# A change to a kernel

A Trainium2 kernel in Tile. Each change is traced through the code before it is run; then its result is given, and at the end why.

## The inputs

From the reference program:

~~~python
kernel_name = 'mk_conv_preact_d1_conv_nchw256_8b64b0'
def setup_inputs(seed: int = 0):
    np.random.seed(seed)
    _w = jnp.asarray
    def _rec_inputs():
        import jax
        import jax.numpy as jnp
        _gk = jax.random.key(seed)
        x = 7.22e-05 + 1 * jax.random.normal(jax.random.fold_in(_gk, 1), (32, 256, 32, 32), jnp.float32)
        return x
    x = _rec_inputs()
    def _L0_conv_setup():
        import jax, jax.numpy as jnp
        import numpy as np
        N_HEADS = 8
        EMBED_C = 256
        OUT_C = 256
        MASK_CENTER = True
        def _to_multihead(t):
            B, C, S = t.shape
            return jnp.transpose(t.reshape(B, N_HEADS, C // N_HEADS, S), (0, 1, 3, 2))
        key = jax.random.key(seed)
        ks = jax.random.split(key, 5)
        B, C, H, W = (32, 256, 32, 32)
        x = jax.random.normal(ks[0], (B, C, H, W), dtype=jnp.float32)
        s = 1.0 / np.sqrt(C)
        q_w = jax.random.normal(ks[1], (EMBED_C, C), dtype=jnp.float32) * s
        q_b = jax.random.normal(ks[2], (EMBED_C,), dtype=jnp.float32) * s
        kv_w = jax.random.normal(ks[3], (EMBED_C + OUT_C, C), dtype=jnp.float32) * s
        kv_b = jax.random.normal(ks[4], (EMBED_C + OUT_C,), dtype=jnp.float32) * s
        return {'x': x, 'q_w': q_w, 'q_b': q_b, 'kv_w': kv_w, 'kv_b': kv_b}
    _L0_conv_all = _L0_conv_setup()
    _L0_conv_in = {k: v for k, v in _L0_conv_all.items() if k in ('q_w', 'q_b', 'kv_w', 'kv_b', )}
    del _L0_conv_all
    return {
        "x": x,
        "L0_conv_q_w": _L0_conv_in["q_w"],
        "L0_conv_q_b": _L0_conv_in["q_b"],
        "L0_conv_kv_w": _L0_conv_in["kv_w"],
        "L0_conv_kv_b": _L0_conv_in["kv_b"],
    }
~~~

## The kernel

This version passes the check below. Parts that the changes do not touch are left out, as marked.

~~~python
import math
from contextlib import ExitStack
import concourse.bass as bass
import concourse.tile as tile
from concourse import mybir
from concourse.masks import make_identity
from concourse._compat import with_exitstack
F32 = mybir.dt.float32
I32 = mybir.dt.int32
AF = mybir.ActivationFunctionType
ALU = mybir.AluOpType
AX = mybir.AxisListType
ENG = mybir.EngineType
PSUM = bass.MemoryType.PSUM
P = 128
HD = 32
CPG = 8
HALF = 512
MASKED = -10000.0
LOWEST = -1.0e30
SUM_MIN = 1.0e-20
SUM_MAX = 1.0e20
HALFBANK = HALF // 2
ROW = 64
# ... lines 25 to 34 left out
):
    nc = tc.nc
    B, C, H, W = x.shape
    S = H * W
    NG = C // P
    NB = S // P
    NH = S // HALF
    BPH = HALF // P
    SCALE = 1.0 / math.sqrt(HD)
    const = ctx.enter_context(tc.tile_pool(name="const", bufs=1))
    x_in = x.rearrange("b (g p) h w -> b p g (h w)", p=P)
    x_out = out.rearrange("b (g p) h w -> b p g (h w)", p=P)
    ident = const.tile([P, P], F32, name="ident")
    make_identity(nc, ident)
    ones = const.tile([P, 1], F32, name="ones")
    nc.gpsimd.memset(ones, 1.0)
    power = const.tile([P, NG], F32, name="power")
    nc.gpsimd.memset(power, -0.5)
    pick = const.tile([P, HD], F32, name="pick")
    nc.gpsimd.memset(pick, 1.0)
    avg = const.tile([P, P // CPG, CPG], F32, name="avg")
# ... lines 56 to 59 left out
    )
    nc.gpsimd.affine_select(
        out=avg, in_=avg, pattern=[[CPG, P // CPG], [0, CPG]],
        compare_op=ALU.is_ge, fill=0.0, base=CPG - 1, channel_multiplier=-1,
    )
    avg = avg.rearrange("p a b -> p (a b)")
    in_range = const.tile([P, ROW + 1], F32, name="in_range")
    nc.gpsimd.memset(in_range, 1.0)
    eps = const.tile([P, 1], F32, name="eps")
    nc.gpsimd.memset(eps, 1e-5)
    wT = const.tile([P, NG, 3 * C], F32, name="wT")
    qk_bias = const.tile([P, 2, NG], F32, name="qk_bias")
    v_bias_col = const.tile([P, NG], F32, name="v_bias_col")
    def unshifted():
        live = {}
        bank_free = tc.alloc_semaphore("bank_free")
        xpool = tc.alloc_tile_pool(name="xpool", bufs=4)
        def load(b):
            live["x", b] = xpool.tile([P, NG, S], F32, tag="x", name=f"x_{b}")
            for g in range(NG):
                nc.sync.dma_start(out=live["x", b][:, g, :], in_=x_in[b, :, g, :])
        load(0)
        work = tc.alloc_tile_pool(name="work", bufs=2)
        qkpool = tc.alloc_tile_pool(name="qkpool", bufs=3)
        epool = tc.alloc_tile_pool(name="epool", bufs=3)
        small = tc.alloc_tile_pool(name="small", bufs=2)
        dram = tc.alloc_tile_pool(name="dram", bufs=2, space=bass.MemoryType.DRAM)
        ps_s = tc.alloc_tile_pool(name="ps_s", bufs=3, space=PSUM)
        ps_o = tc.alloc_tile_pool(name="ps_o", bufs=1, space=PSUM)
        ps_m = tc.alloc_tile_pool(name="ps_m", bufs=1, space=PSUM)
        pools = [xpool, work, qkpool, epool, small, dram, ps_s, ps_o, ps_m]
        def misc(name):
            return ps_m.tile([P, HALF], F32, tag="misc", name=name)
        def load_weights():
            for n, w in enumerate((q_w, kv_w[0:C], kv_w[C : 2 * C])):
                live["wn", n] = epool.tile([P, 4, HALFBANK], F32, tag="eh", bufs=4, name=f"wn_{n}")[:, :NG, :C]
                nc.sync.dma_start(out=live["wn", n], in_=w.rearrange("(o p) c -> p o c", p=P))
            nc.sync.dma_start(out=qk_bias[:, 0, :], in_=q_b.rearrange("(g p) -> p g", p=P))
            nc.sync.dma_start(out=qk_bias[:, 1, :], in_=kv_b[0:C].rearrange("(g p) -> p g", p=P))
            nc.sync.dma_start(out=v_bias_col, in_=kv_b[C : 2 * C].rearrange("(g p) -> p g", p=P))
        def turn_weights(n):
            wn = live["wn", n]
            pt = ps_s.tile([P, 2, HALF], F32, tag="sT", name=f"wt_{n}")
            for cc in range(NG):
                for o in range(NG):
                    nc.tensor.transpose(pt[:, cc, o * P : (o + 1) * P], wn[:, o, cc * P : (cc + 1) * P], ident)
            nc.scalar.copy(wT[:, :, n * C : (n + 1) * C], pt[:, :, :C])
        def keep_busy(n):
            pt = ps_s.tile([P, 2, HALF], F32, tag="sT", name="busy")
            for _ in range(n):
                nc.tensor.matmul(pt[:, 0, :P], lhsT=ident, rhs=ident, start=True, stop=True)
        def spare(name):
            live["turn"] = live.get("turn", -1) + 1
            if live["turn"] in (1, 3, 5):
                return ps_o.tile([P, HALF], F32, tag="acc", name=name)
            return misc(name)
        def product(out, lhsT, rhs, start=True, stop=True):
            for c in range(P // HD):
                part = slice(HD * c, HD * (c + 1))
                nc.tensor.matmul(
                    out[part], lhsT=lhsT[:, part], rhs=rhs, start=start, stop=stop, skip_group_check=True
                )
        def norm_channels(b, g):
            if g == 0:
                live["mv", b] = small.tile([P, NG, 2], F32, tag="mv", name=f"mv_{b}")
            st = small.tile([P, NH, 6], F32, tag="st", name=f"st_{b}_{g}")
            for c in range(NH):
                nc.vector.bn_stats(st[:, c, :], live["x", b][:, g, c * HALF : (c + 1) * HALF])
            nc.vector.bn_aggr(live["mv", b][:, g, :], st)
        def norm_mean(b):
            mv = live["mv", b]
            pm = misc(f"pm_{b}")
            product(pm[:, :NG], avg, mv[:, :, 0])
            mean = small.tile([P, NG], F32, tag="mean", name=f"mean_{b}")
            nc.scalar.activation(mean, pm[:, :NG], AF.Identity, scale=-1.0)
            live["minus_mean", b] = mean
        def norm_deviation(b):
            mv, minus_mean = live["mv", b], live["minus_mean", b]
            dev = small.tile([P, NG], F32, tag="dev", name=f"dev_{b}")
            nc.vector.tensor_add(dev, mv[:, :, 0], minus_mean)
            nc.vector.tensor_mul(dev, dev, dev)
            nc.vector.tensor_add(dev, dev, mv[:, :, 1])
            live["dev", b] = dev
        def norm_variance(b):
            pv = misc(f"pv_{b}")
            product(pv[:, :NG], avg, live.pop(("dev", b)))
            rstd = small.tile([P, NG], F32, tag="rstd", name=f"rstd_{b}")
            nc.scalar.activation(rstd, pv[:, :NG], AF.Identity, bias=eps)
            live["rstd", b] = rstd
        def norm_rstd(b):
            rstd = live["rstd", b]
            nc.gpsimd.tensor_tensor(rstd, rstd, power, ALU.pow)
            live["shift", b] = small.tile([P, NG], F32, tag="shift", name=f"shift_{b}")
            nc.gpsimd.tensor_tensor(live["shift", b], live["minus_mean", b], rstd, ALU.mult)
        def norm_apply(b, hf, g):
            if (hf, g) == (0, 0):
                live["xn", b] = work.tile([P, NG, S], F32, tag="xn", name=f"xn_{b}")
            cols = slice(hf * HALF, (hf + 1) * HALF)
            xn, xt = live["xn", b][:, g, cols], live["x", b][:, g, cols]
            rstd = live["rstd", b][:, g : g + 1]
            if b == 0:
                nc.vector.tensor_scalar(xn, xt, live["minus_mean", b][:, g : g + 1], rstd, ALU.add, ALU.mult)
            else:
                nc.scalar.activation(xn, xt, AF.Identity, bias=live["shift", b][:, g : g + 1], scale=rstd)
        def project_qk(b, g, n, hf):
            key = ("qk"[n], b, g)
            if hf == 0:
                live[key] = qkpool.tile([P, S], F32, tag="qk"[n], name=f"{'qk'[n]}_{b}_{g}")
# ... lines 168 to 177 left out
        def project_v(b, n):
            if n == 0:
                live["v", b] = work.tile([P, NB, C], F32, tag="v", name=f"v_{b}")
            pp = spare(f"ppv_{b}_{n}").rearrange("p (s c) -> p s c", c=C)
            for s in range(2):
                for cc in range(NG):
                    product(
                        pp[:, s, :], live["xn", b][:, cc, (2 * n + s) * P : (2 * n + s + 1) * P],
                        wT[:, cc, 2 * C : 3 * C], start=cc == 0, stop=cc == NG - 1,
                    )
            nc.scalar.copy(live["v", b][:, 2 * n : 2 * n + 2, :], pp)
        def projections(b):
            qk = [[lambda g=g, hf=hf, n=n: project_qk(b, g, n, hf) for n in range(2)] for g in range(NG) for hf in range(NH)]
            v = [lambda n=n: project_v(b, n) for n in range(NB // 2)]
            return qk[0] + v[:1] + qk[1][:1] + v[1:2] + qk[1][1:] + qk[2] + v[2:] + qk[3]
        def piece(g, hf, k, part=None):
            d = k - hf * BPH
            if d == 1:
                blocks = [(k, slice(P, HALF), slice(P, HALF)), (k + 2, slice(0, P), slice(3 * P, HALF))]
            elif d == 2:
                blocks = [(k, slice(0, HALFBANK), slice(HALFBANK, HALF))]
            elif part is not None:
                blocks = [(k, slice(0, HALFBANK), slice(part * HALFBANK, (part + 1) * HALFBANK))]
            else:
                blocks = [(k, slice(0, HALF), slice(0, HALF))]
            return g, hf, k, part, tuple(blocks)
        def scores_of(pc, pair, j, n=0):
            b, (g, hf, k, part, blocks) = pc
            rows = slice(HD * j, HD * (j + 1))
            kb, cols, of = blocks[n]
            return nc.tensor.matmul(
                pair[:, cols], lhsT=live["k", b, g][rows, kb * P : (kb + 1) * P],
                rhs=live["q", b, g][rows, hf * HALF + of.start : hf * HALF + of.stop],
                start=True, stop=True, skip_group_check=True,
            )
        def mask(pc, e):
            g, hf, k, part, blocks = pc
            if k < hf * BPH:
                return
            n = len(blocks)
            diagonal = e[:, :, : n * P].rearrange("p j (n q) -> p j n q", q=P)
            nc.gpsimd.affine_select(
                out=diagonal, in_=diagonal, pattern=[[0, 4], [0, n], [1, P]],
                compare_op=ALU.is_gt, fill=0.0, base=0, channel_multiplier=-1,
            )
            if k == 0:
                nc.gpsimd.memset(e[0:1, :, 0:1], 1.0)
        def scores(b, full, half):
            tag = "e0" if full[2] == 0 else "e"
            name = f"{b}_{full[0]}_{full[1]}_{full[2]}"
            e = epool.tile([P, 4, HALF], F32, tag=tag, bufs=4 if tag == "e0" else 3, name=f"{tag}_{name}")
            eh = epool.tile([P, 4, HALFBANK], F32, tag="eh", bufs=4, name=f"eh_{name}")
            pairs = [ps_s.tile([P, 2, HALF], F32, tag="sT", name=f"sT_{name}_{a}") for a in range(3)]
            short = pairs[2].rearrange("p bank (n q) -> p bank n q", n=2)
            first = [scores_of((b, half), short[:, j % 2, 1, :], j) for j in (2, 3)]
            for n in range(len(full[4])):
                for j in range(4):
                    scores_of((b, full), pairs[j // 2][:, j % 2, :], j, n)
            for ins in first:
                ins.then_inc(bank_free, 1)
                tc.no_tile_sem_insts.add(ins.ins.name)
            live["free"] = live.get("free", 0) + len(first)
            wait = nc.tensor.wait_ge(bank_free, live["free"])
            for ins in first:
                tc.declare_no_dep(wait.ins, ins.ins, reason="the semaphore orders them")
            for j in range(2):
                lo = scores_of((b, half), short[:, j, 0, :], j)
                for ins in first:
                    tc.declare_no_dep(lo.ins, ins.ins, reason="the semaphore orders them")
            for a in range(3):
                if a == 2:
                    exp = nc.scalar.activation(eh.rearrange("p (n bank) q -> p bank n q", n=2), short, AF.Exp)
                else:
                    nc.scalar.activation(e[:, 2 * a : 2 * a + 2, :], pairs[a], AF.Exp)
            for ins in first:
                tc.add_to_no_dep_group(f"first_{name}", ins.ins)
                tc.add_to_no_dep_group("first", ins.ins)
            tc.declare_no_dep(exp.ins, group=f"first_{name}", reason="through the last two products")
            tc.declare_fence(exp.ins, group=f"first_{name}")
            mask(full, e)
            mask(half, eh)
            live["e", b, full], live["e", b, half] = e, eh
        def values(b, pc, summed=True):
            g, hf, k, part, blocks = pc
            first, last = k == 0, k == hf * BPH + (1 if hf == 0 else 2)
            e = live.pop(("e", b, pc)) if summed else live["e", b, pc]
            if first:
                live["acc"] = ps_o.tile([P, HALF], F32, tag="acc", name=f"acc_{b}_{g}_{hf}")
                live["sum", b, g, hf] = e
            acc, total = live["acc"], live["sum", b, g, hf]
            for kb, cols, of in blocks:
                for j in range(4):
                    h = 4 * g + j
                    nc.tensor.matmul(
                        acc[HD * j : HD * (j + 1), of], lhsT=live["v", b][:, kb, h * HD : (h + 1) * HD],
                        rhs=e[:, j, cols], start=first, stop=last, skip_group_check=True,
                    )
                if not first and summed:
                    nc.vector.tensor_add(total[:, :, of], total[:, :, of], e[:, :, cols])
            if last:
                num = work.tile([P, HALF], F32, tag="num", bufs=8, name=f"num_{b}_{g}_{hf}")
                nc.scalar.copy(num, acc)
                live["num", b, NH * g + hf] = num
        def fold(b, n, rows):
            total = live["sum", b, *divmod(n, NH)]
            if (n, rows) == (1, HD):
                nc.gpsimd.drain()
            nc.gpsimd.dma_start(out=total[:rows], in_=total[rows : 2 * rows], accum_op=ALU.add)
        def stack(b, n):
            if n == 0:
                live["folded", b] = work.tile([P, 4, HALF], F32, tag="folded", bufs=1, name=f"folded_{b}")
            total = live.pop(("sum", b, *divmod(n, NH)))
            nc.sync.dma_start(out=live["folded", b][n * HD : (n + 1) * HD], in_=total[:HD])
        def sum_folded(b, heads):
            if heads.start == 0:
                live["rows", b] = small.tile([P, ROW], F32, tag="rows", name=f"rows_{b}")
            for j in heads:
                turned = small.tile([P, HALF], F32, tag="den", name=f"turned_{b}_{j}")
                nc.vector.transpose(turned, live["folded", b][:, j, :])
                nc.vector.tensor_reduce(
                    live["rows", b][:, j * HALF // HD : (j + 1) * HALF // HD],
                    turned.rearrange("p (k r) -> p k r", r=HD), AX.X, ALU.add,
                )
        def sum_keys(pd, e, cols, of, start=True, stop=True):
            for j in range(4):
                nc.tensor.matmul(
                    pd[HD * j : HD * (j + 1), of], lhsT=pick, rhs=e[:, j, cols],
                    start=start, stop=stop, skip_group_check=True,
                )
        def sum_piece(b, pc, start=False, stop=False):
            if start:
                live["pd", b] = misc(f"pd_{b}")
            e = live.pop(("e", b, pc))
            for kb, cols, of in pc[4]:
                sum_keys(live["pd", b], e, cols, of, start, stop)
        def sum_total(b):
            sum_keys(
                live["pd", b], live["sum", b, NG - 1, NH - 1], slice(0, HALF), slice(0, HALF), False, False
            )
        def sums(b, g, hf):
            n = NH * g + hf
            den = small.tile([P, HALF], F32, tag="den", name=f"den_{b}_{n}")
            if (b, n) == (B - 1, 3):
                pd = live["pd", b]
            else:
                pd = misc(f"pd_{b}_{n}")
                sum_keys(pd, live.pop(("sum", b, g, hf)), slice(0, HALF), slice(0, HALF))
            if n >= 2:
                most = small.tile([P, 1], F32, tag="most", name=f"most_{n}")
                nc.scalar.activation(den, pd, AF.Identity, accum_out=most)
                live["most", n], live["den", n] = most, pd if n == 3 else den
                return
            nc.scalar.copy(den, pd)
            if n == 0:
                live["sums", b] = dram.tile([4, 4, HALF], F32, tag="sums", name=f"sums_{b}")
            nc.sync.dma_start(out=live["sums", b][n], in_=den[::HD, :])
        def spread_rows(t):
            return t.rearrange("n j (r c) -> (n j r) c", c=ROW)
        def gather(b, ns):
            if ns.start == 0:
                live["rows", b] = small.tile([P, ROW], F32, tag="rows", name=f"rows_{b}")
            part = slice(ns.start * HD, ns.stop * HD)
            nc.sync.dma_start(out=live["rows", b][part], in_=spread_rows(live["sums", b])[part])
        def check_sums(b, ns):
            part = slice(ns.start * HD, ns.stop * HD)
            rows, ok = live["rows", b][part], in_range[part, :ROW]
            nc.vector.scalar_tensor_tensor(ok, rows, SUM_MIN, ok, ALU.is_ge, ALU.mult)
            nc.vector.scalar_tensor_tensor(ok, rows, SUM_MAX, ok, ALU.is_le, ALU.mult)
        def invert(b, ns):
            part = slice(ns.start * HD, ns.stop * HD)
            inv = small.tile([P, ROW], F32, tag="inv", name=f"inv_{b}_{ns.start}")
            nc.vector.reciprocal(inv[part], live["rows", b][part])
            live["inv", b] = dram.tile([4, 4, HALF], F32, tag="inv", name=f"inverses_{b}_{ns.start}")
            if b == B - 1:
                nc.sync.dma_start(out=spread_rows(live["inv", b])[part], in_=inv[part])
            else:
                turned = small.tile([P, ROW], F32, tag="inv_turned", name=f"inv_turned_{b}")
                nc.vector.transpose(turned, inv)
                for n in ns:
                    nc.sync.dma_start(
                        out=live["inv", b][n].rearrange("(a j) (m c) -> (j m) a c", a=2, c=HD),
                        in_=turned[n * HD : (n + 1) * HD].rearrange("p (a c) -> p a c", a=2),
                    )
            for n in ns:
                nc.sync.dma_start(
                    out=inverses(b, n),
                    in_=live["inv", b][n].unsqueeze(1).broadcast_to([4, HD, HALF]),
                )
        def inverses(b, n):
            if b < B - 1:
                live["rb", b, n] = work.tile([P, HALF], F32, tag="rb", bufs=4, name=f"rb_{b}_{n}")
            else:
                if n == 0:
                    live["rb_last"] = work.tile([P, 4, HALF], F32, tag="folded", bufs=1, name="rb_last")
                live["rb", b, n] = live["rb_last"][:, n, :]
            return live["rb", b, n]
        def finish(b, n, within=slice(0, HALF)):
            g, hf = divmod(n, NH)
            cols = slice(hf * HALF + within.start, hf * HALF + within.stop)
            num, rb, xt = live["num", b, n], live["rb", b, n][:, within], live["x", b]
            nc.vector.tensor_mul(rb, num[:, within], rb)
            nc.vector.scalar_tensor_tensor(rb, rb, v_bias_col[:, g : g + 1], xt[:, g, cols], ALU.add, ALU.add)
            if cols.start == 0:
                nc.vector.tensor_copy(rb[:, 0:1], xt[:, g, 0:1])
            nc.sync.dma_start(out=x_out[b, :, g, cols], in_=rb)
        def quotient_aside(b, n, within=slice(0, HALF)):
            g, hf = divmod(n, NH)
            cols = slice(hf * HALF + within.start, hf * HALF + within.stop)
            num, rb = live["num", b, n], live["rb", b, n][:, within]
            nc.gpsimd.tensor_tensor(rb, num[:, within], rb, ALU.mult)
            nc.gpsimd.tensor_tensor(rb, rb, live["x", b][:, g, cols], ALU.add)
        def out_aside(b, n, within=slice(0, HALF)):
            g, hf = divmod(n, NH)
            cols = slice(hf * HALF + within.start, hf * HALF + within.stop)
            rb = live["rb", b, n][:, within]
            nc.scalar.activation(rb, rb, AF.Identity, bias=v_bias_col[:, g : g + 1])
            if cols.start == 0:
                nc.scalar.copy(rb[:, 0:1], live["x", b][:, g, 0:1])
            nc.sync.dma_start(out=x_out[b, :, g, cols], in_=rb)
        def check_here(n, ok):
            least = small.tile([P, 1], F32, tag="least", name=f"least_{n}")
            junk = small.tile([P, HALF], F32, tag="den", name=f"junk_{n}")
            nc.vector.tensor_scalar(junk, live["den", n], SUM_MIN, 1.0, ALU.is_ge, ALU.min, accum_out=least)
            nc.vector.scalar_tensor_tensor(ok, live["most", n], SUM_MAX, least, ALU.is_le, ALU.mult)
        def invert_here(b, n, within):
            nc.vector.reciprocal(live["rb", b, n][:, within], live["den", n][:, within])
        def end_last(b):
            worst = const.tile([P, 1], F32, name="worst")
            ok = const.tile([P, 1], F32, name="ok")
            nc.vector.tensor_reduce(worst, in_range, AX.X, ALU.min)
            both = [slice(c * HALFBANK, (c + 1) * HALFBANK) for c in range(2)]
            inverses(b, 3)
            invert_here(b, 3, both[0])
            quotient_aside(b, 3, both[0])
            check_here(3, ok)
            invert_here(b, 3, both[1])
            pc = ps_o.tile([P, HALF], F32, tag="acc", name="pc")
            nc.tensor.matmul(pc[0:1, 0:1], lhsT=worst, rhs=ok, start=True, stop=True)
            outside = const.tile([1, 1], I32, name="outside")
            nc.vector.tensor_scalar(outside, pc[0:1, 0:1], -1.0, float(P), ALU.mult, ALU.add)
            out_aside(b, 3, both[0])
            finish(b, 3, both[1])
            return outside
        visits, products = [], []
        for g in range(NG):
            f = [[piece(g, 0, k) for k in range(3)], [piece(g, 1, k) for k in range(7)]]
# ... lines 424 to 432 left out
        N = len(visits)
        at, after = {}, {}
        def when(i, f, where=at):
            where.setdefault(i, []).append(f)
        def prepare(b, whens):
            for n, f in zip(whens, [
                lambda: norm_channels(b, 0), lambda: norm_channels(b, 1), lambda: norm_mean(b),
                lambda: norm_deviation(b), lambda: norm_variance(b), lambda: norm_rstd(b),
            ] + [lambda hf=hf, g=g: norm_apply(b, hf, g) for hf in range(NH) for g in range(NG)]):
                if n is None:
                    f()
                else:
                    when(n, f, after)
        PROJECT = (-5, -4, -3, -2, -1, 0, 1, 2, 3, 4, 5, 6)
        PREPARE = (-16, -15, -9, -9, -8, -8, -7, -6, -5, -3)
        SUMS = (3, 7, 9, 13)
        FINISH = ((N + 13, N + 13, N + 14, N + 15), (N + 9, N + 9, N + 10, N + 10))
        every = range(4)
        with tc.manual_schedule(engines={ENG.PE, ENG.Activation, ENG.DVE, ENG.Pool}):
            load_weights()
            if B > 1:
                load(1)
            junk = small.tile([P, 1], F32, tag="most", name="junk")
# ... lines 456 to 473 left out
            for n, f in zip((None, None, None, 0, 0, 0) + PROJECT[6:], units):
                if n is None:
                    f()
                else:
                    when(n, f)
            if B > 1:
                prepare(1, (None, None, 0, 1, 2, 2, 3, 4, 5, 7))
            for b in range(B):
                first, last, late = b * N, b == B - 1, b == B - 2
                if b >= 1:
                    for n, f in zip(PROJECT if not last else PROJECT[:-1] + (8,), projections(b)):
                        when(first + n, f)
                if b >= 2:
                    when(max(first - 2 * N + 6, 0), lambda b=b: load(b))
                    prepare(b, [first + n for n in PREPARE])
                for n in every:
                    v = first + (N if last and n == 3 else SUMS[n])
                    if last:
                        when(v, lambda b=b, n=n: sums(b, *divmod(n, NH)), after)
                    else:
                        when(v, lambda b=b, n=n: fold(b, n, 2 * HD), after)
                        when(v + 2, lambda b=b, n=n: fold(b, n, HD), after)
                        when(v + 4, lambda b=b, n=n: stack(b, n))
                if not last:
                    when(first + N + 6, lambda b=b: sum_folded(b, every[:2]), after)
                    when(first + N + 7, lambda b=b: sum_folded(b, every[2:]), after)
                    when(first + N + 8, lambda b=b: check_sums(b, every))
                    when(first + N + 8, lambda b=b: invert(b, every))
                    for n in every:
                        when(first + FINISH[late][n], lambda b=b, n=n: finish(b, n), at if FINISH[late][n] == N + 10 else after)
                else:
                    for n in every[:2]:
                        when(first + N - 5 + n, lambda b=b, n=n: gather(b, every[n : n + 1]))
                        when(first + N - 4 + n, lambda b=b, n=n: check_sums(b, every[n : n + 1]))
                        when(first + N - 4 + n, lambda b=b, n=n: invert(b, every[n : n + 1]))
                        when(first + N - 2 + 2 * n, lambda b=b, n=n: quotient_aside(b, n), after)
                        when(first + N - 1 + n, lambda b=b, n=n: out_aside(b, n), after)
                    when(first + N - 2, lambda b=b: check_here(2, in_range[:, ROW : ROW + 1]))
                    when(first + N - 2, lambda b=b: inverses(b, 2))
                    when(first + N - 2, lambda b=b: invert_here(b, 2, slice(0, HALF)))
                    when(first + N, lambda b=b: finish(b, 2))
            for i in range(B * N + 1):
                if i < B * N:
                    scores(i // N, *visits[i % N])
                for f in at.pop(i, ()):
                    f()
                for n, pc in enumerate(products[(i - 1) % N] if i else ()):
                    values((i - 1) // N, pc, i < B * N - 2)
                    if i == B * N:
                        sum_piece(B - 1, pc, stop=n == 1)
                        if n == 0:
                            sum_total(B - 1)
                if i == B * N - 1:
                    for n, pc in enumerate(products[N - 2] + products[N - 3]):
                        sum_piece(B - 1, pc, start=n == 0)
                for f in after.pop(i, ()):
                    f()
            assert not at and not after
            outside = end_last(B - 1)
        for p in reversed(pools):
# ... lines 534 to 538 left out
    def shifted():
        with ExitStack() as inner:
            pool = inner.enter_context(tc.tile_pool(name="g_pool", bufs=1))
            rows = inner.enter_context(tc.tile_pool(name="g_rows", bufs=2))
            ps_a = inner.enter_context(tc.tile_pool(name="g_ps_a", bufs=2, space=PSUM))
            ps_b = inner.enter_context(tc.tile_pool(name="g_ps_b", bufs=2, space=PSUM))
            ps_c = inner.enter_context(tc.tile_pool(name="g_ps_c", bufs=2, space=PSUM))
            v_bias = pool.tile([P, C], F32, name="v_bias")
            nc.sync.dma_start(out=v_bias, in_=kv_b[C : 2 * C].rearrange("(o c) -> o c", o=1).broadcast_to([P, C]))
            masked_bias = pool.tile([P, 1], F32, name="masked_bias")
            nc.gpsimd.memset(masked_bias, MASKED)
            hidden_i = pool.tile([P, NB], I32, name="hidden_i")
            nc.gpsimd.iota(hidden_i, pattern=[[-P, NB]], base=S, channel_multiplier=-1)
            hidden = pool.tile([P, NB], F32, name="hidden")
            nc.vector.tensor_copy(hidden, hidden_i)
            mask = pool.tile([P, P], F32, name="mask")
# ... lines 555 to 559 left out
            with tc.For_i(0, B, 1) as b:
                xt = pool.tile([P, NG, S], F32, name="g_x")
                nc.sync.dma_start(out=xt, in_=x_in[bass.ds(b, 1)].rearrange("o p g s -> p (o g) s"))
                mv = rows.tile([P, NG, 2], F32, name="g_mv")
                for g in range(NG):
                    st = rows.tile([P, NH, 6], F32, name="g_st")
# ... lines 566 to 568 left out
                pm = ps_c.tile([P, HALF], F32, tag="c", name="g_pm")
                nc.tensor.matmul(pm[:, :NG], lhsT=avg, rhs=mv[:, :, 0], start=True, stop=True)
                mean = rows.tile([P, NG], F32, name="g_mean")
                nc.vector.tensor_copy(mean, pm[:, :NG])
                dev = rows.tile([P, NG], F32, name="g_dev")
# ... lines 574 to 576 left out
                pv = ps_c.tile([P, HALF], F32, tag="c", name="g_pv")
                nc.tensor.matmul(pv[:, :NG], lhsT=avg, rhs=dev, start=True, stop=True)
                rstd = rows.tile([P, NG], F32, name="g_rstd")
                nc.vector.tensor_scalar_add(rstd, pv[:, :NG], 1e-5)
                nc.gpsimd.tensor_tensor(rstd, rstd, power, ALU.pow)
                xn = pool.tile([P, NG, S], F32, name="g_xn")
# ... lines 583 to 586 left out
                v = pool.tile([P, NB, C], F32, name="g_v")
                for k in range(NB):
                    pp = ps_c.tile([P, HALF], F32, tag="c", name="g_ppv")
# ... lines 590 to 595 left out
                y = pool.tile([P, NG, S], F32, name="g_y")
                for g in range(NG):
                    qk = []
                    for n in range(2):
                        t = pool.tile([P, S], F32, name=f"g_{'qk'[n]}")
                        for hf in range(NH):
                            pp = ps_c.tile([P, HALF], F32, tag="c", name="g_pp")
# ... lines 603 to 613 left out
                    for i in range(NB):
                        n_k = (i + 1) * P
                        acc = ps_c.tile([P, HALF], F32, tag="c", name="g_acc")
                        for j in range(4):
                            part = slice(HD * j, HD * (j + 1))
                            h = 4 * g + j
                            sc = ps_a.tile([P, S], F32, tag="sc", name="g_sc")
# ... lines 621 to 628 left out
                            shift = rows.tile([P, 1], F32, name="g_shift")
                            nc.vector.tensor_reduce(shift, sc[:, :n_k], AX.X, ALU.max)
                            nc.vector.tensor_scalar(shift, shift, -1.0, -MASKED, ALU.mult, ALU.min)
                            rest = rows.tile([P, 1], F32, name="g_rest")
                            nc.scalar.activation(rest, shift, AF.Exp, bias=masked_bias)
                            nc.vector.tensor_mul(rest, rest, hidden[:, i : i + 1])
                            e = rows.tile([P, S], F32, name="g_e")
                            total = rows.tile([P, 1], F32, name="g_total")
# ... lines 637 to 640 left out
                            eT = rows.tile([P, NB, P], F32, name="g_eT")
                            for k in range(i + 1):
                                pt = ps_b.tile([P, P], F32, tag="pt", name="g_pt")
# ... lines 644 to 657 left out
_INS = ["x", "L0_conv_q_w", "L0_conv_q_b", "L0_conv_kv_w", "L0_conv_kv_b"]
def kernel(**inputs):
# ... lines 660 to 666 left out
    for name in _INS:
        a = _np.ascontiguousarray(inputs[name])
        arrays[f"in_{name}_dram"] = a
        args.append(nc.dram_tensor(f"in_{name}_dram", a.shape, _mybir.dt.from_np(a.dtype), kind="ExternalInput").ap())
    shape = inputs["x"].shape
    args.append(nc.dram_tensor("out_0_dram", shape, _mybir.dt.float32, kind="ExternalOutput").ap())
# ... lines 673 to 677 left out
~~~

## The check

Each version is built for the chip and then run in the instruction-level simulator with its race detector on. The run must end, and the outputs must be finite and agree with the reference within bounds. A version can fail by a data race, a semaphore race, a deadlock, NaN or inf, wrong values, a read of memory that it has not written, or a refusal by the build. The simulator fills memory that was never written with NaN and refuses most reads of bytes that still belong to an earlier tile. Tile gives a tile its slot at its first write; tiles of one tag take their slots in the order in which the code first writes them, while other ready work may be reordered; a deadlock over slots is found when the kernel is built.

## Change 1, to the kernel above

~~~diff
--- before.py
+++ after.py
@@ -63,7 +63,7 @@
         compare_op=ALU.is_ge, fill=0.0, base=CPG - 1, channel_multiplier=-1,
     )
     avg = avg.rearrange("p a b -> p (a b)")
-    in_range = const.tile([P, ROW + 1], F32, name="in_range")
+    in_range = const.tile([P, ROW], F32, name="in_range")
     nc.gpsimd.memset(in_range, 1.0)
     eps = const.tile([P, 1], F32, name="eps")
     nc.gpsimd.memset(eps, 1e-5)
@@ -210,18 +210,18 @@
                 rhs=live["q", b, g][rows, hf * HALF + of.start : hf * HALF + of.stop],
                 start=True, stop=True, skip_group_check=True,
             )
-        def mask(pc, e):
+        def mask(pc, e, heads=slice(0, 4)):
             g, hf, k, part, blocks = pc
             if k < hf * BPH:
                 return
             n = len(blocks)
-            diagonal = e[:, :, : n * P].rearrange("p j (n q) -> p j n q", q=P)
+            diagonal = e[:, heads, : n * P].rearrange("p j (n q) -> p j n q", q=P)
             nc.gpsimd.affine_select(
-                out=diagonal, in_=diagonal, pattern=[[0, 4], [0, n], [1, P]],
+                out=diagonal, in_=diagonal, pattern=[[0, heads.stop - heads.start], [0, n], [1, P]],
                 compare_op=ALU.is_gt, fill=0.0, base=0, channel_multiplier=-1,
             )
             if k == 0:
-                nc.gpsimd.memset(e[0:1, :, 0:1], 1.0)
+                nc.gpsimd.memset(e[0:1, heads, 0:1], 1.0)
         def scores(b, full, half):
             tag = "e0" if full[2] == 0 else "e"
             name = f"{b}_{full[0]}_{full[1]}_{full[2]}"
@@ -229,10 +229,12 @@
             eh = epool.tile([P, 4, HALFBANK], F32, tag="eh", bufs=4, name=f"eh_{name}")
             pairs = [ps_s.tile([P, 2, HALF], F32, tag="sT", name=f"sT_{name}_{a}") for a in range(3)]
             short = pairs[2].rearrange("p bank (n q) -> p bank n q", n=2)
-            first = [scores_of((b, half), short[:, j % 2, 1, :], j) for j in (2, 3)]
+            last = b == B - 1 and full[:2] == (NG - 1, NH - 1) and half[2] == NB - 2
+            first = [] if last else [scores_of((b, half), short[:, j % 2, 1, :], j) for j in (2, 3)]
             for n in range(len(full[4])):
                 for j in range(4):
                     scores_of((b, full), pairs[j // 2][:, j % 2, :], j, n)
+                first = first or [scores_of((b, half), short[:, j % 2, 1, :], j) for j in (2, 3)]
             for ins in first:
                 ins.then_inc(bank_free, 1)
                 tc.no_tile_sem_insts.add(ins.ins.name)
@@ -254,17 +256,18 @@
                 tc.add_to_no_dep_group("first", ins.ins)
             tc.declare_no_dep(exp.ins, group=f"first_{name}", reason="through the last two products")
             tc.declare_fence(exp.ins, group=f"first_{name}")
-            mask(full, e)
+            for heads in (range(2), range(2, 4)) if last else (range(4),):
+                mask(full, e, slice(heads.start, heads.stop))
             mask(half, eh)
             live["e", b, full], live["e", b, half] = e, eh
         def values(b, pc, summed=True):
             g, hf, k, part, blocks = pc
             first, last = k == 0, k == hf * BPH + (1 if hf == 0 else 2)
-            e = live.pop(("e", b, pc)) if summed else live["e", b, pc]
+            e = live.pop(("e", b, pc))
             if first:
                 live["acc"] = ps_o.tile([P, HALF], F32, tag="acc", name=f"acc_{b}_{g}_{hf}")
                 live["sum", b, g, hf] = e
-            acc, total = live["acc"], live["sum", b, g, hf]
+            acc = live["acc"]
             for kb, cols, of in blocks:
                 for j in range(4):
                     h = 4 * g + j
@@ -273,8 +276,11 @@
                         rhs=e[:, j, cols], start=first, stop=last, skip_group_check=True,
                     )
                 if not first and summed:
+                    total = live["sum", b, g, hf]
                     nc.vector.tensor_add(total[:, :, of], total[:, :, of], e[:, :, cols])
-            if last:
+            if last and (b, g, hf) == (B - 1, NG - 1, NH - 1):
+                live["num", b, NH * g + hf] = acc
+            elif last:
                 num = work.tile([P, HALF], F32, tag="num", bufs=8, name=f"num_{b}_{g}_{hf}")
                 nc.scalar.copy(num, acc)
                 live["num", b, NH * g + hf] = num
@@ -304,64 +310,38 @@
                     pd[HD * j : HD * (j + 1), of], lhsT=pick, rhs=e[:, j, cols],
                     start=start, stop=stop, skip_group_check=True,
                 )
-        def sum_piece(b, pc, start=False, stop=False):
-            if start:
-                live["pd", b] = misc(f"pd_{b}")
-            e = live.pop(("e", b, pc))
+        def sum_piece(b, pc, stop=False):
+            e = live["e", b, pc]
             for kb, cols, of in pc[4]:
-                sum_keys(live["pd", b], e, cols, of, start, stop)
-        def sum_total(b):
-            sum_keys(
-                live["pd", b], live["sum", b, NG - 1, NH - 1], slice(0, HALF), slice(0, HALF), False, False
-            )
-        def sums(b, g, hf):
-            n = NH * g + hf
-            den = small.tile([P, HALF], F32, tag="den", name=f"den_{b}_{n}")
-            if (b, n) == (B - 1, 3):
-                pd = live["pd", b]
+                sum_keys(live["den", 3], e, cols, of, False, stop)
+        def sums(b, n):
+            pd = misc(f"pd_{b}_{n}")
+            sum_keys(pd, live.pop(("sum", b, *divmod(n, NH))), slice(0, HALF), slice(0, HALF), True, n < 3)
+            if n == 3:
+                live["den", n] = pd
             else:
-                pd = misc(f"pd_{b}_{n}")
-                sum_keys(pd, live.pop(("sum", b, g, hf)), slice(0, HALF), slice(0, HALF))
-            if n >= 2:
-                most = small.tile([P, 1], F32, tag="most", name=f"most_{n}")
-                nc.scalar.activation(den, pd, AF.Identity, accum_out=most)
-                live["most", n], live["den", n] = most, pd if n == 3 else den
-                return
-            nc.scalar.copy(den, pd)
-            if n == 0:
-                live["sums", b] = dram.tile([4, 4, HALF], F32, tag="sums", name=f"sums_{b}")
-            nc.sync.dma_start(out=live["sums", b][n], in_=den[::HD, :])
-        def spread_rows(t):
-            return t.rearrange("n j (r c) -> (n j r) c", c=ROW)
-        def gather(b, ns):
-            if ns.start == 0:
-                live["rows", b] = small.tile([P, ROW], F32, tag="rows", name=f"rows_{b}")
-            part = slice(ns.start * HD, ns.stop * HD)
-            nc.sync.dma_start(out=live["rows", b][part], in_=spread_rows(live["sums", b])[part])
-        def check_sums(b, ns):
-            part = slice(ns.start * HD, ns.stop * HD)
-            rows, ok = live["rows", b][part], in_range[part, :ROW]
+                live["den", n] = small.tile([P, HALF], F32, tag="den", name=f"den_{b}_{n}")
+                nc.scalar.copy(live["den", n], pd)
+        def check_sums(rows):
+            ok = in_range[:, : rows.shape[1]]
             nc.vector.scalar_tensor_tensor(ok, rows, SUM_MIN, ok, ALU.is_ge, ALU.mult)
             nc.vector.scalar_tensor_tensor(ok, rows, SUM_MAX, ok, ALU.is_le, ALU.mult)
-        def invert(b, ns):
-            part = slice(ns.start * HD, ns.stop * HD)
-            inv = small.tile([P, ROW], F32, tag="inv", name=f"inv_{b}_{ns.start}")
-            nc.vector.reciprocal(inv[part], live["rows", b][part])
-            live["inv", b] = dram.tile([4, 4, HALF], F32, tag="inv", name=f"inverses_{b}_{ns.start}")
-            if b == B - 1:
-                nc.sync.dma_start(out=spread_rows(live["inv", b])[part], in_=inv[part])
-            else:
-                turned = small.tile([P, ROW], F32, tag="inv_turned", name=f"inv_turned_{b}")
-                nc.vector.transpose(turned, inv)
-                for n in ns:
-                    nc.sync.dma_start(
-                        out=live["inv", b][n].rearrange("(a j) (m c) -> (j m) a c", a=2, c=HD),
-                        in_=turned[n * HD : (n + 1) * HD].rearrange("p (a c) -> p a c", a=2),
-                    )
-            for n in ns:
+        def invert(b):
+            rows = live["rows", b]
+            check_sums(rows)
+            inv = small.tile([P, ROW], F32, tag="inv", name=f"inv_{b}")
+            nc.vector.reciprocal(inv, rows)
+            turned = small.tile([P, ROW], F32, tag="inv_turned", name=f"inv_turned_{b}")
+            nc.vector.transpose(turned, inv)
+            spread = dram.tile([4, 4, HALF], F32, tag="inv", name=f"inverses_{b}")
+            for n in range(4):
                 nc.sync.dma_start(
-                    out=inverses(b, n),
-                    in_=live["inv", b][n].unsqueeze(1).broadcast_to([4, HD, HALF]),
+                    out=spread[n].rearrange("(a j) (m c) -> (j m) a c", a=2, c=HD),
+                    in_=turned[n * HD : (n + 1) * HD].rearrange("p (a c) -> p a c", a=2),
+                )
+            for n in range(4):
+                nc.sync.dma_start(
+                    out=inverses(b, n), in_=spread[n].unsqueeze(1).broadcast_to([4, HD, HALF]),
                 )
         def inverses(b, n):
             if b < B - 1:
@@ -371,6 +351,20 @@
                     live["rb_last"] = work.tile([P, 4, HALF], F32, tag="folded", bufs=1, name="rb_last")
                 live["rb", b, n] = live["rb_last"][:, n, :]
             return live["rb", b, n]
+        def invert_here(b, n, within=slice(0, HALF)):
+            if within.start == 0:
+                inverses(b, n)
+            k = (within.stop - within.start) // HD
+            turned = small.tile([P, HALF], F32, tag="den", name=f"turned_{b}_{n}_{within.start}")[:, : k * HD]
+            nc.vector.transpose(turned, live["den", n][:, within])
+            rows = turned.rearrange("p (k r) -> p k r", r=HD)[:, :, 0]
+            check_sums(rows)
+            inv = small.tile([P, ROW], F32, tag="inv", name=f"inv_{b}_{n}_{within.start}")[:, :k]
+            nc.vector.reciprocal(inv, rows)
+            nc.vector.transpose(
+                live["rb", b, n][:, within].rearrange("p (k r) -> p k r", r=HD),
+                inv.unsqueeze(2).broadcast_to([P, k, HD]),
+            )
         def finish(b, n, within=slice(0, HALF)):
             g, hf = divmod(n, NH)
             cols = slice(hf * HALF + within.start, hf * HALF + within.stop)
@@ -380,43 +374,29 @@
             if cols.start == 0:
                 nc.vector.tensor_copy(rb[:, 0:1], xt[:, g, 0:1])
             nc.sync.dma_start(out=x_out[b, :, g, cols], in_=rb)
-        def quotient_aside(b, n, within=slice(0, HALF)):
+        def finish_aside(b, n):
             g, hf = divmod(n, NH)
-            cols = slice(hf * HALF + within.start, hf * HALF + within.stop)
-            num, rb = live["num", b, n], live["rb", b, n][:, within]
-            nc.gpsimd.tensor_tensor(rb, num[:, within], rb, ALU.mult)
-            nc.gpsimd.tensor_tensor(rb, rb, live["x", b][:, g, cols], ALU.add)
-        def out_aside(b, n, within=slice(0, HALF)):
-            g, hf = divmod(n, NH)
-            cols = slice(hf * HALF + within.start, hf * HALF + within.stop)
-            rb = live["rb", b, n][:, within]
+            cols = slice(hf * HALF, (hf + 1) * HALF)
+            rb, xt = live["rb", b, n], live["x", b]
+            nc.gpsimd.tensor_tensor(rb, live["num", b, n], rb, ALU.mult)
+            nc.gpsimd.tensor_tensor(rb, rb, xt[:, g, cols], ALU.add)
             nc.scalar.activation(rb, rb, AF.Identity, bias=v_bias_col[:, g : g + 1])
             if cols.start == 0:
-                nc.scalar.copy(rb[:, 0:1], live["x", b][:, g, 0:1])
+                nc.scalar.copy(rb[:, 0:1], xt[:, g, 0:1])
             nc.sync.dma_start(out=x_out[b, :, g, cols], in_=rb)
-        def check_here(n, ok):
-            least = small.tile([P, 1], F32, tag="least", name=f"least_{n}")
-            junk = small.tile([P, HALF], F32, tag="den", name=f"junk_{n}")
-            nc.vector.tensor_scalar(junk, live["den", n], SUM_MIN, 1.0, ALU.is_ge, ALU.min, accum_out=least)
-            nc.vector.scalar_tensor_tensor(ok, live["most", n], SUM_MAX, least, ALU.is_le, ALU.mult)
-        def invert_here(b, n, within):
-            nc.vector.reciprocal(live["rb", b, n][:, within], live["den", n][:, within])
         def end_last(b):
+            both = [slice(c * HALFBANK, (c + 1) * HALFBANK) for c in range(2)]
+            for part in both:
+                invert_here(b, 3, part)
             worst = const.tile([P, 1], F32, name="worst")
-            ok = const.tile([P, 1], F32, name="ok")
             nc.vector.tensor_reduce(worst, in_range, AX.X, ALU.min)
-            both = [slice(c * HALFBANK, (c + 1) * HALFBANK) for c in range(2)]
-            inverses(b, 3)
-            invert_here(b, 3, both[0])
-            quotient_aside(b, 3, both[0])
-            check_here(3, ok)
-            invert_here(b, 3, both[1])
-            pc = ps_o.tile([P, HALF], F32, tag="acc", name="pc")
-            nc.tensor.matmul(pc[0:1, 0:1], lhsT=worst, rhs=ok, start=True, stop=True)
+            pc = misc("pc")
+            nc.tensor.matmul(pc[0:1, 0:1], lhsT=worst, rhs=ones, start=True, stop=True)
+            finish(b, 3, both[1])
+            finish(b, 2)
             outside = const.tile([1, 1], I32, name="outside")
             nc.vector.tensor_scalar(outside, pc[0:1, 0:1], -1.0, float(P), ALU.mult, ALU.add)
-            out_aside(b, 3, both[0])
-            finish(b, 3, both[1])
+            finish(b, 3, both[0])
             return outside
         visits, products = [], []
         for g in range(NG):
@@ -446,7 +426,7 @@
         PROJECT = (-5, -4, -3, -2, -1, 0, 1, 2, 3, 4, 5, 6)
         PREPARE = (-16, -15, -9, -9, -8, -8, -7, -6, -5, -3)
         SUMS = (3, 7, 9, 13)
-        FINISH = ((N + 13, N + 13, N + 14, N + 15), (N + 9, N + 9, N + 10, N + 10))
+        FINISH = (N + 13, N + 13, N + 14, N + 15)
         every = range(4)
         with tc.manual_schedule(engines={ENG.PE, ENG.Activation, ENG.DVE, ENG.Pool}):
             load_weights()
@@ -479,53 +459,51 @@
             if B > 1:
                 prepare(1, (None, None, 0, 1, 2, 2, 3, 4, 5, 7))
             for b in range(B):
-                first, last, late = b * N, b == B - 1, b == B - 2
+                first, last = b * N, b == B - 1
                 if b >= 1:
                     for n, f in zip(PROJECT if not last else PROJECT[:-1] + (8,), projections(b)):
                         when(first + n, f)
                 if b >= 2:
                     when(max(first - 2 * N + 6, 0), lambda b=b: load(b))
                     prepare(b, [first + n for n in PREPARE])
-                for n in every:
-                    v = first + (N if last and n == 3 else SUMS[n])
-                    if last:
-                        when(v, lambda b=b, n=n: sums(b, *divmod(n, NH)), after)
-                    else:
+                if not last:
+                    for n in every:
+                        v = first + SUMS[n]
                         when(v, lambda b=b, n=n: fold(b, n, 2 * HD), after)
                         when(v + 2, lambda b=b, n=n: fold(b, n, HD), after)
                         when(v + 4, lambda b=b, n=n: stack(b, n))
-                if not last:
                     when(first + N + 6, lambda b=b: sum_folded(b, every[:2]), after)
                     when(first + N + 7, lambda b=b: sum_folded(b, every[2:]), after)
-                    when(first + N + 8, lambda b=b: check_sums(b, every))
-                    when(first + N + 8, lambda b=b: invert(b, every))
+                    when(first + N + 8, lambda b=b: invert(b))
+                if b < B - 2:
                     for n in every:
-                        when(first + FINISH[late][n], lambda b=b, n=n: finish(b, n), at if FINISH[late][n] == N + 10 else after)
+                        when(first + FINISH[n], lambda b=b, n=n: finish(b, n), after)
+                elif not last:
+                    for n in every[:2]:
+                        when(first + N + 10 + n, lambda b=b, n=n: finish(b, n), after)
+                    for n in every[2:]:
+                        when(first + 2 * N, lambda b=b, n=n: finish_aside(b, n), after)
                 else:
-                    for n in every[:2]:
-                        when(first + N - 5 + n, lambda b=b, n=n: gather(b, every[n : n + 1]))
-                        when(first + N - 4 + n, lambda b=b, n=n: check_sums(b, every[n : n + 1]))
-                        when(first + N - 4 + n, lambda b=b, n=n: invert(b, every[n : n + 1]))
-                        when(first + N - 2 + 2 * n, lambda b=b, n=n: quotient_aside(b, n), after)
-                        when(first + N - 1 + n, lambda b=b, n=n: out_aside(b, n), after)
-                    when(first + N - 2, lambda b=b: check_here(2, in_range[:, ROW : ROW + 1]))
-                    when(first + N - 2, lambda b=b: inverses(b, 2))
-                    when(first + N - 2, lambda b=b: invert_here(b, 2, slice(0, HALF)))
-                    when(first + N, lambda b=b: finish(b, 2))
+                    for n in every[:3]:
+                        v = first + SUMS[n]
+                        when(v, lambda b=b, n=n: sums(b, n), after)
+                        v += 1 + n // 2
+                        when(v, lambda b=b, n=n: invert_here(b, n), after)
+                        if n < 2:
+                            when(v, lambda b=b, n=n: finish(b, n), after)
             for i in range(B * N + 1):
                 if i < B * N:
                     scores(i // N, *visits[i % N])
                 for f in at.pop(i, ()):
                     f()
-                for n, pc in enumerate(products[(i - 1) % N] if i else ()):
-                    values((i - 1) // N, pc, i < B * N - 2)
-                    if i == B * N:
+                pcs = products[(i - 1) % N] if i else ()
+                if i == B * N:
+                    for n, pc in enumerate(pcs):
                         sum_piece(B - 1, pc, stop=n == 1)
-                        if n == 0:
-                            sum_total(B - 1)
+                for pc in pcs:
+                    values((i - 1) // N, pc, i < B * N)
                 if i == B * N - 1:
-                    for n, pc in enumerate(products[N - 2] + products[N - 3]):
-                        sum_piece(B - 1, pc, start=n == 0)
+                    sums(B - 1, 3)
                 for f in after.pop(i, ()):
                     f()
             assert not at and not after
~~~

### Trace

1. The hunks, in order.
 - `in_range` shrinks from `[P, ROW + 1]` to `[P, ROW]`.
 - `mask` gains `heads`.
 - `scores`: for one late visit the two `first` products move behind the first block of `full`, and the mask is split in two. Semaphore `bank_free`, tag `sT`.
 - `values` always pops `e`, and `total` is looked up later. The last group leaves its numerator in PSUM tag `acc`.
 - `sum_piece`, `sums`, `check_sums` and `invert` are rewritten. The DRAM tag `sums`, `gather` and tag `most` of `sums` go.
 - `invert_here` is new: two DVE transposes, tags `den` and `inv`, output through `inverses` (tag `rb` or `folded`).
 - `finish_aside` replaces the two aside halves, and `check_here` goes. `end_last` uses `misc("pc")`.
 - The schedule: `FINISH` is flattened, and the last batch inverts at `SUMS[n] + 1 + n // 2`. The final loop sums the last pieces before their values.

2. `in_range`: is column `ROW` still read? `check_sums` takes `in_range[:, : rows.shape[1]]`, with widths 64, 16 or 8. `end_last` reduces the whole tile, which the memset wrote. Nothing printed touches column 64.

3. `mask`: for the late visit, heads 0:2 then 2:4. The view is `e[:, 0:2, : n * P]` and the pattern `[[0, 2], [0, n], [1, P]]`, so the sizes match. Otherwise `range(4)` gives slice(0, 4), as before. Both halves follow the exps that write `e`.

4. `scores`, late visit: can two row tiles meet in one bank? `first` holds heads 2 and 3, one per bank of `pairs[2]`. Heads 0 and 1 write the same banks later, behind `wait_ge(bank_free, live["free"])`. The count still rises by 2 before the wait, and both increments sit on the matmuls themselves, so they mark completion. The `full` products use banks of `pairs[0]` and `pairs[1]`. With two blocks, `first or [...]` does not issue them a second time. The order of first writes in `sT` becomes 0, 1, 2, and the earlier exps free slots without needing the later ones. This place is sound.

5. `values` and the last sums: at i = B*N-1, `values` runs with `summed` true, so the DVE adds products[N-2] into `total`. Then `sums(B - 1, 3)` issues `sum_keys(..., True, False)` over all 512 columns in each quadrant, which sets the bits. At i = B*N, `sum_piece` reads `live["e", ...]` without popping and accumulates into `live["den", 3]`. `values` then pops `e` and, with `summed` false, never asks for the popped `sum`. Every key exists when it is read.

6. `invert_here`, arithmetic: `den` has 32 equal rows per quadrant. The block transpose puts the sum of column 32k+r at partition 32j+r in all 32 columns of block k, and `[:, :, 0]` takes one. After the reciprocal, the broadcast over 32 columns and a second block transpose give 1/sum of column 32k+c in every row. The values are right. For n = 3 the input is PSUM fp32, which VectorE may read. The Trainium skill does not say whether the transpose takes a step-0 input in three dimensions.

7. `invert_here`, destination: it calls `inverses(b, n)` when `within.start == 0`. For b = B-1 and n = 0 that makes `live["rb_last"] = work.tile([P, 4, HALF], F32, tag="folded", bufs=1, name="rb_last")`. The first write is the second transpose of that same call. Who holds the single slot of `folded` then?

8. Let L = (B-1)*N = 31N be the first visit of the last batch. The schedule for it has `v = first + SUMS[n]`, then `v += 1 + n // 2`. For n = 0 that is v = L+3, then L+4, in `after`. So the DVE transpose into `rb_last` stands at i = L+4.

9. Batch B-2 starts at L-N. Its tile `folded_{B-2}` is made in `stack(b, 0)`, at (L-N)+7. Its readers are `sum_folded(b, every[:2])` at (L-N)+N+6 = L+6 and `sum_folded(b, every[2:])` at L+7. Each reader is `nc.vector.transpose(turned, live["folded", b][:, j, :])` on the DVE. N cancels, so the left-out visit list does not matter for these readers. `stack` for n = 0 comes earlier than `rb_last` when 7-N < 4, which any N above 3 gives; `SUMS` reaching 13 and the products of a batch make N far larger than that.

10. Could the scheduler put the readers first? The block is under `tc.manual_schedule(engines={ENG.PE, ENG.Activation, ENG.DVE, ENG.Pool})`, which names the DVE, so its instructions keep code order. The transpose at L+4 waits for the slot of `folded_{B-2}`. That slot is released only after the DVE transposes at L+6 and L+7, which are queued behind it. The Trainium skill gives VectorE a strict FIFO queue, so nothing overtakes. The wait closes on itself.

11. Does the earlier code order this differently? There the last batch first called `inverses` from `invert(b, ns)` at first + N - 4, and those writes were DMAs. Counting pieces, each g has 8 full-width and 2 half-width ones, 18 full widths over both; a visit takes one full and one half, so N = 12 and the call fell at L+8, past the readers at L+7. The new code moves the same first write to L+4 and leaves tag and `bufs=1` alone.

12. Remaining places. Tag `den` (2 slots): each tile is read by the DVE soon after its write, with no cycle seen. `misc("pc")` waits for the transposes of `pd_3`, which precede it. `finish(b, 3, ...)` reads `acc` in PSUM as its only PSUM tensor input on the DVE. `finish_aside` runs on GpSimd for B-2 only, whose `num` is in SBUF.

13. Weighing: steps 2 to 6 and 12 show sound values and ordering. Steps 8 to 10 show a cycle through the one slot of `folded`, independent of timing and met when slots are given out. The forecast is a deadlock, found by the build, at the first `invert_here` of the last batch.

Verdict before the run: it deadlocks (chance of passing: 5 in 100).

### Result

The version deadlocked.

~~~text
DeadlockException: Deadlock detected!
Tile rb_last_20181 (needed by I-20188, InstStreamTranspose from kernel.py::364) is waiting for a slot of tag 'folded' of pool 'work' (bufs=1); all of that tag's slots are held by folded_30_19695.
If the tiles on a line above must be live at the same time, raise bufs= for their tag or give some of them another tag.
  line 651, in kernel: with _tile.TileContext(nc) as tc:
~~~

## Trying a fix

Steps 7 to 10 found this: `rb_last_20181` is the last batch's tile, I-20188 the second transpose of `invert_here` at L+4, `folded_30_19695` the holder whose readers follow. The repair delays that call to L+7, behind `sum_folded` but ahead of `sums(b, 1)`, which needs a `den` slot.

~~~diff
--- before.py
+++ after.py
@@ -488,5 +488,5 @@
                         v = first + SUMS[n]
                         when(v, lambda b=b, n=n: sums(b, n), after)
-                        v += 1 + n // 2
+                        v += (4, 1, 2)[n]
                         when(v, lambda b=b, n=n: invert_here(b, n), after)
                         if n < 2:
~~~

At L+7 the list `after` runs `sum_folded`, `invert_here`, `finish`, then `sums(b, 1)`, so every reader of `folded_30` precedes `rb_last`. `den_31_0` now keeps one of two `den` slots through L+6 and L+7; the `turned` tiles rotate through the other, and it is freed before `den_31_1`. `num` needs at most seven of eight slots. What remains is a later fault that the deadlock hid, such as the step-0 transpose; passing is likely. Chance of passing: 83 in 100.

The patched version passed the check.

The pass confirms the order at L+7, so the fault is cured; the version was not run on a chip. "`num` needs at most seven of eight slots" is false: by visit L batch 30's four stand beside batch 29's four, whose first `finish` is at L+1; eight still fit. The patch gives up three visits of the earlier first quotient. Two `folded` slots, 8 KiB more per partition, were not tried.

## Why change 1 failed

A tag with `bufs=1` holds one tile at a time: the new tile's first write has to follow the old tile's last reader on an in-order queue. The rule comes from the code and the message. The tag and `bufs=1` were the same in the passing kernel. There `invert` for n = 0 stood at first + N - 4, visit 8 for N = 12, and the first writes of `rb_last` were DMAs from `nc.sync`, which did not stand in the DVE queue ahead of the readers of `folded`.

On a chip. The build stops while the instructions are being ordered, so no program exists and nothing reaches a chip.

The trace in hindsight. The forecast was right. Steps 8 to 10 decided it, and they hold.

The N = 12 of step 11 rests partly on the left-out visit list; the comparison with the earlier code and the count of `num` need it, while the cycle does not, since N cancels there. Step 11 speaks of "the same first write", which is false: the change also turned it from a DMA on `nc.sync`, an engine that `manual_schedule` does not name, into a DVE transpose. Step 1 calls `invert_here` new, but the kernel before has a function of that name, with one reciprocal, which the change rewrote. Step 10 inferred from the name `manual_schedule` that DVE keeps code order, and the result agrees. The doubt of step 6, a transpose with a step-0 input, is settled for the check by the patched version, which keeps that line.

To carry over. When a change moves the first write of a tile that shares a `bufs=1` tag onto a queue kept in code order, or to an earlier place on it, compare that place with the places of the previous tile's last readers on the same queue.
